# Attention softmax: exponent taken straight from the PSUM scores on the Scalar engine, with bias and accumulated row sums, and the Vector-engine steps around it

A Trainium2 kernel in raw Bass, reviewed for correctness before it was run.

## The reference

~~~python
import numpy as np
import jax
import jax.numpy as jnp
def _softmax(x, axis=-1):
    return jax.nn.softmax(x, axis=axis)
def _gelu(x):
    return jax.nn.gelu(x, approximate=True)
def _silu(x):
    return jax.nn.silu(x)
def _sigmoid(x):
    return jax.nn.sigmoid(x)
def _layernorm(x, axis=-1, eps=1e-05):
    m = jnp.mean(x, axis=axis, keepdims=True)
    v = jnp.var(x, axis=axis, keepdims=True)
    return (x - m) / jnp.sqrt(v + eps)
def _scatter_add(tgt, idx, src, axis=0):
    return tgt.at[idx].add(src)
def _segment_sum(src, seg, n):
    return jax.ops.segment_sum(src, seg, n)
kernel_name = 'mk_macaron_d1_jaxref_r8_7cb82f'
def setup_inputs(seed: int=0):
    np.random.seed(seed)
    _w = jnp.asarray
    def _L0_attn_setup():
        import jax, jax.numpy as jnp
        import numpy as np
        DIM = 128
        HEADS = 16
        HIDDEN = 512
        EPS_ATTN = 1e-06
        EPS_LN = 1e-05
        def layer_norm(x, g, b):
            mu = jnp.mean(x, axis=-1, keepdims=True)
            var = jnp.var(x, axis=-1, keepdims=True)
            return (x - mu) * jax.lax.rsqrt(var + EPS_LN) * g + b
        key = jax.random.key(seed)
        ks = jax.random.split(key, 8)
        s = 0.02
        return {'x': jax.random.normal(ks[0], (4, 512, DIM), jnp.float32), 'norm1_g': jnp.ones((DIM,), jnp.float32), 'norm1_b': jnp.zeros((DIM,), jnp.float32), 'qkv_w': jax.random.normal(ks[1], (3 * DIM, DIM), jnp.float32) * s, 'proj_w': jax.random.normal(ks[2], (DIM, DIM), jnp.float32) * s, 'proj_b': jnp.zeros((DIM,), jnp.float32), 'norm2_g': jnp.ones((DIM,), jnp.float32), 'norm2_b': jnp.zeros((DIM,), jnp.float32), 'fc1_w': jax.random.normal(ks[3], (HIDDEN, DIM), jnp.float32) * s, 'fc1_b': jnp.zeros((HIDDEN,), jnp.float32), 'fc2_w': jax.random.normal(ks[4], (DIM, HIDDEN), jnp.float32) * s, 'fc2_b': jnp.zeros((DIM,), jnp.float32)}
    _L0_attn_in = _L0_attn_setup()
    def _L0_ffn_setup():
        import jax, jax.numpy as jnp
        import numpy as np
        DIM = 128
        DEPTH = 6
        HEADS = 16
        DIM_HEAD = 64
        WINDOW = 32
        INNER = HEADS * DIM_HEAD
        DIM_INNER = int(DIM * 4 * 2 / 3)
        QK_SCALE = 8.0
        def shift_tokens(t):
            a, s = jnp.split(t, 2, -1)
            s = jnp.pad(s, ((0, 0), (1, 0), (0, 0)))[:, :-1]
            return jnp.concatenate([a, s], -1)
        def l2norm(t):
            return t / jnp.maximum(jnp.linalg.norm(t, axis=-1, keepdims=True), 1e-12)
        def rotate_half(x):
            x1, x2 = jnp.split(x, 2, -1)
            return jnp.concatenate([-x2, x1], -1)
        def rotary_tables(n):
            half = jnp.arange(0, DIM_HEAD, 2, dtype=jnp.float32)
            inv_freq = 1.0 / 10000.0 ** (half / DIM_HEAD)
            t = jnp.arange(n, dtype=jnp.float32)
            freqs = t[:, None] * inv_freq[None, :]
            freqs = jnp.concatenate([freqs, freqs], -1)
            base_scale = (half + 0.4 * DIM_HEAD) / (1.4 * DIM_HEAD)
            power = (t - n // 2) / (WINDOW // 2)
            scale = base_scale[None, :] ** power[:, None]
            scale = jnp.concatenate([scale, scale], -1)
            return (freqs, scale)
        def local_attention(q, k, v):
            b, h, n, d = q.shape
            w = WINDOW
            nw = n // w
            bq = q.reshape(b, h, nw, w, d)
            bk = k.reshape(b, h, nw, w, d)
            bv = v.reshape(b, h, nw, w, d)
            def look(t):
                p = jnp.pad(t, ((0, 0), (0, 0), (1, 0), (0, 0), (0, 0)))
                return jnp.concatenate([p[:, :, :nw], p[:, :, 1:]], axis=3)
            bk2, bv2 = (look(bk), look(bv))
            seq = jnp.arange(n).reshape(nw, w)
            seq_p = jnp.pad(seq, ((1, 0), (0, 0)), constant_values=-1)
            jt = jnp.concatenate([seq_p[:nw], seq_p[1:]], axis=1)
            it = seq[:, :, None]
            jb = jt[:, None, :]
            mask = (it < jb) | (it > jb + w) | (jb == -1)
            sim = jnp.einsum('bhwie,bhwje->bhwij', bq, bk2) * QK_SCALE
            sim = jnp.where(mask, -jnp.finfo(sim.dtype).max, sim)
            attn = jax.nn.softmax(sim, -1)
            out = jnp.einsum('bhwij,bhwje->bhwie', attn, bv2)
            return out.reshape(b, h, n, d)
        def attn_layer(x, Wqkv, qs, ksc, Wo):
            b, n, _ = x.shape
            qkv = x @ Wqkv
            q, k, v = jnp.split(qkv, 3, -1)
            sh = lambda t: t.reshape(b, n, HEADS, DIM_HEAD).transpose(0, 2, 1, 3)
            q, k, v = (sh(q), sh(k), sh(v))
            q = l2norm(q) * qs
            k = l2norm(k) * ksc
            freqs, scale = rotary_tables(n)
            cos, sin = (jnp.cos(freqs), jnp.sin(freqs))
            q = q * cos * scale + rotate_half(q) * sin * scale
            inv = 1.0 / scale
            k = k * cos * inv + rotate_half(k) * sin * inv
            out = local_attention(q, k, v)
            out = out.transpose(0, 2, 1, 3).reshape(b, n, INNER)
            return out @ Wo
        def ffn_layer(x, g, bln, W1, b1, W2, b2):
            mu = x.mean(-1, keepdims=True)
            var = ((x - mu) ** 2).mean(-1, keepdims=True)
            xn = (x - mu) / jnp.sqrt(var + 1e-05) * g + bln
            hg = xn @ W1 + b1
            a, gate = jnp.split(hg, 2, -1)
            return a * jax.nn.gelu(gate, approximate=False) @ W2 + b2
        key = jax.random.key(seed)
        ks = jax.random.split(key, 8)
        B, N = (2, 256)
        init = lambda k, shape: jax.random.normal(k, shape, jnp.float32) * 0.02
        return {'x': jax.random.normal(ks[0], (B, N, DIM), jnp.float32), 'Wqkv': init(ks[1], (DEPTH, DIM, 3 * INNER)), 'q_scale': jnp.ones((DEPTH, DIM_HEAD), jnp.float32), 'k_scale': jnp.ones((DEPTH, DIM_HEAD), jnp.float32), 'Wo': init(ks[2], (DEPTH, INNER, DIM)), 'ln_g': jnp.ones((DEPTH, DIM), jnp.float32), 'ln_b': jnp.zeros((DEPTH, DIM), jnp.float32), 'W1': init(ks[3], (DEPTH, DIM, 2 * DIM_INNER)), 'b1': jnp.zeros((DEPTH, 2 * DIM_INNER), jnp.float32), 'W2': init(ks[4], (DEPTH, DIM_INNER, DIM)), 'b2': jnp.zeros((DEPTH, DIM), jnp.float32)}
    _L0_ffn_in = _L0_ffn_setup()
    _d = {'L0_attn_x': _L0_attn_in['x'], 'L0_attn_norm1_g': _L0_attn_in['norm1_g'], 'L0_attn_norm1_b': _L0_attn_in['norm1_b'], 'L0_attn_qkv_w': _L0_attn_in['qkv_w'], 'L0_attn_proj_w': _L0_attn_in['proj_w'], 'L0_attn_proj_b': _L0_attn_in['proj_b'], 'L0_attn_norm2_g': _L0_attn_in['norm2_g'], 'L0_attn_norm2_b': _L0_attn_in['norm2_b'], 'L0_attn_fc1_w': _L0_attn_in['fc1_w'], 'L0_attn_fc1_b': _L0_attn_in['fc1_b'], 'L0_attn_fc2_w': _L0_attn_in['fc2_w'], 'L0_attn_fc2_b': _L0_attn_in['fc2_b'], 'L0_ffn_Wqkv': _L0_ffn_in['Wqkv'], 'L0_ffn_q_scale': _L0_ffn_in['q_scale'], 'L0_ffn_k_scale': _L0_ffn_in['k_scale'], 'L0_ffn_Wo': _L0_ffn_in['Wo'], 'L0_ffn_ln_g': _L0_ffn_in['ln_g'], 'L0_ffn_ln_b': _L0_ffn_in['ln_b'], 'L0_ffn_W1': _L0_ffn_in['W1'], 'L0_ffn_b1': _L0_ffn_in['b1'], 'L0_ffn_W2': _L0_ffn_in['W2'], 'L0_ffn_b2': _L0_ffn_in['b2']}
    _x0 = _d['L0_attn_x']
    _d['L0_attn_x'] = jax.random.normal(jax.random.fold_in(jax.random.key(seed), 1), (1, 2048, 128), dtype=_x0.dtype)
    del _x0
    return _d
def reference(L0_attn_x, L0_attn_norm1_g, L0_attn_norm1_b, L0_attn_qkv_w, L0_attn_proj_w, L0_attn_proj_b, L0_attn_norm2_g, L0_attn_norm2_b, L0_attn_fc1_w, L0_attn_fc1_b, L0_attn_fc2_w, L0_attn_fc2_b, L0_ffn_Wqkv, L0_ffn_q_scale, L0_ffn_k_scale, L0_ffn_Wo, L0_ffn_ln_g, L0_ffn_ln_b, L0_ffn_W1, L0_ffn_b1, L0_ffn_W2, L0_ffn_b2):
    def _L0_attn_ref(x, norm1_g, norm1_b, qkv_w, proj_w, proj_b, norm2_g, norm2_b, fc1_w, fc1_b, fc2_w, fc2_b):
        import jax, jax.numpy as jnp
        import numpy as np
        DIM = 128
        HEADS = 16
        HIDDEN = 512
        EPS_ATTN = 1e-06
        EPS_LN = 1e-05
        def layer_norm(x, g, b):
            mu = jnp.mean(x, axis=-1, keepdims=True)
            var = jnp.var(x, axis=-1, keepdims=True)
            return (x - mu) * jax.lax.rsqrt(var + EPS_LN) * g + b
        B, N, C = x.shape
        H = HEADS
        d = C // H
        h = layer_norm(x, norm1_g, norm1_b)
        qkv = jnp.einsum('bnc,oc->bno', h, qkv_w)
        qkv = qkv.reshape(B, N, 3, H, d)
        q = jnp.transpose(qkv[:, :, 0], (0, 2, 1, 3))
        k = jnp.transpose(qkv[:, :, 1], (0, 2, 1, 3))
        v = jnp.transpose(qkv[:, :, 2], (0, 2, 1, 3))
        q = jax.nn.elu(q) + 1.0
        k = jax.nn.elu(k) + 1.0
        kv = jnp.einsum('bhnd,bhne->bhde', k, v)
        ksum = jnp.sum(k, axis=2)
        z = 1.0 / (jnp.einsum('bhnd,bhd->bhn', q, ksum) + EPS_ATTN)
        attn_out = jnp.einsum('bhnd,bhde->bhne', q, kv) * z[..., None]
        attn_out = jnp.transpose(attn_out, (0, 2, 1, 3)).reshape(B, N, C)
        attn_out = jnp.einsum('bnc,oc->bno', attn_out, proj_w) + proj_b
        x = x + attn_out
        h = layer_norm(x, norm2_g, norm2_b)
        h = jax.nn.gelu(jnp.einsum('bnc,hc->bnh', h, fc1_w) + fc1_b, approximate=False)
        h = jnp.einsum('bnh,ch->bnc', h, fc2_w) + fc2_b
        return x + h
    def _L0_ffn_ref(x, Wqkv, q_scale, k_scale, Wo, ln_g, ln_b, W1, b1, W2, b2):
        import jax, jax.numpy as jnp
        import numpy as np
        DIM = 128
        DEPTH = 6
        HEADS = 16
        DIM_HEAD = 64
        WINDOW = 32
        INNER = HEADS * DIM_HEAD
        DIM_INNER = int(DIM * 4 * 2 / 3)
        QK_SCALE = 8.0
        def shift_tokens(t):
            a, s = jnp.split(t, 2, -1)
            s = jnp.pad(s, ((0, 0), (1, 0), (0, 0)))[:, :-1]
            return jnp.concatenate([a, s], -1)
        def l2norm(t):
            return t / jnp.maximum(jnp.linalg.norm(t, axis=-1, keepdims=True), 1e-12)
        def rotate_half(x):
            x1, x2 = jnp.split(x, 2, -1)
            return jnp.concatenate([-x2, x1], -1)
        def rotary_tables(n):
            half = jnp.arange(0, DIM_HEAD, 2, dtype=jnp.float32)
            inv_freq = 1.0 / 10000.0 ** (half / DIM_HEAD)
            t = jnp.arange(n, dtype=jnp.float32)
            freqs = t[:, None] * inv_freq[None, :]
            freqs = jnp.concatenate([freqs, freqs], -1)
            base_scale = (half + 0.4 * DIM_HEAD) / (1.4 * DIM_HEAD)
            power = (t - n // 2) / (WINDOW // 2)
            scale = base_scale[None, :] ** power[:, None]
            scale = jnp.concatenate([scale, scale], -1)
            return (freqs, scale)
        def local_attention(q, k, v):
            b, h, n, d = q.shape
            w = WINDOW
            nw = n // w
            bq = q.reshape(b, h, nw, w, d)
            bk = k.reshape(b, h, nw, w, d)
            bv = v.reshape(b, h, nw, w, d)
            def look(t):
                p = jnp.pad(t, ((0, 0), (0, 0), (1, 0), (0, 0), (0, 0)))
                return jnp.concatenate([p[:, :, :nw], p[:, :, 1:]], axis=3)
            bk2, bv2 = (look(bk), look(bv))
            seq = jnp.arange(n).reshape(nw, w)
            seq_p = jnp.pad(seq, ((1, 0), (0, 0)), constant_values=-1)
            jt = jnp.concatenate([seq_p[:nw], seq_p[1:]], axis=1)
            it = seq[:, :, None]
            jb = jt[:, None, :]
            mask = (it < jb) | (it > jb + w) | (jb == -1)
            sim = jnp.einsum('bhwie,bhwje->bhwij', bq, bk2) * QK_SCALE
            sim = jnp.where(mask, -jnp.finfo(sim.dtype).max, sim)
            attn = jax.nn.softmax(sim, -1)
            out = jnp.einsum('bhwij,bhwje->bhwie', attn, bv2)
            return out.reshape(b, h, n, d)
        def attn_layer(x, Wqkv, qs, ksc, Wo):
            b, n, _ = x.shape
            qkv = x @ Wqkv
            q, k, v = jnp.split(qkv, 3, -1)
            sh = lambda t: t.reshape(b, n, HEADS, DIM_HEAD).transpose(0, 2, 1, 3)
            q, k, v = (sh(q), sh(k), sh(v))
            q = l2norm(q) * qs
            k = l2norm(k) * ksc
            freqs, scale = rotary_tables(n)
            cos, sin = (jnp.cos(freqs), jnp.sin(freqs))
            q = q * cos * scale + rotate_half(q) * sin * scale
            inv = 1.0 / scale
            k = k * cos * inv + rotate_half(k) * sin * inv
            out = local_attention(q, k, v)
            out = out.transpose(0, 2, 1, 3).reshape(b, n, INNER)
            return out @ Wo
        def ffn_layer(x, g, bln, W1, b1, W2, b2):
            mu = x.mean(-1, keepdims=True)
            var = ((x - mu) ** 2).mean(-1, keepdims=True)
            xn = (x - mu) / jnp.sqrt(var + 1e-05) * g + bln
            hg = xn @ W1 + b1
            a, gate = jnp.split(hg, 2, -1)
            return a * jax.nn.gelu(gate, approximate=False) @ W2 + b2
        for i in range(DEPTH):
            x = attn_layer(shift_tokens(x), Wqkv[i], q_scale[i], k_scale[i], Wo[i]) + x
            x = ffn_layer(shift_tokens(x), ln_g[i], ln_b[i], W1[i], b1[i], W2[i], b2[i]) + x
        return x
    x = L0_attn_x
    x = x + 0.5 * _L0_ffn_ref(_layernorm(x, axis=-1), L0_ffn_Wqkv, L0_ffn_q_scale, L0_ffn_k_scale, L0_ffn_Wo, L0_ffn_ln_g, L0_ffn_ln_b, L0_ffn_W1, L0_ffn_b1, L0_ffn_W2, L0_ffn_b2)
    x = x + _L0_attn_ref(_layernorm(x, axis=-1), L0_attn_norm1_g, L0_attn_norm1_b, L0_attn_qkv_w, L0_attn_proj_w, L0_attn_proj_b, L0_attn_norm2_g, L0_attn_norm2_b, L0_attn_fc1_w, L0_attn_fc1_b, L0_attn_fc2_w, L0_attn_fc2_b)
    x = x + 0.5 * _L0_ffn_ref(_layernorm(x, axis=-1), L0_ffn_Wqkv, L0_ffn_q_scale, L0_ffn_k_scale, L0_ffn_Wo, L0_ffn_ln_g, L0_ffn_ln_b, L0_ffn_W1, L0_ffn_b1, L0_ffn_W2, L0_ffn_b2)
    return x
_drawn_inputs = setup_inputs
def setup_inputs(seed=0):
    import zlib
    import numpy as np
    out = dict(_drawn_inputs(seed))
    spreads = {'L0_attn_norm1_g': (1.0, 0.6),
     'L0_attn_norm1_b': (0.0, 0.8),
     'L0_attn_proj_b': (0.0, 0.463),
     'L0_attn_norm2_g': (1.0, 0.6),
     'L0_attn_norm2_b': (0.0, 2.0),
     'L0_attn_fc1_b': (0.0, 0.8),
     'L0_attn_fc2_b': (0.0, 0.488),
     'L0_ffn_q_scale': (1.0, 0.6),
     'L0_ffn_k_scale': (1.0, 0.6),
     'L0_ffn_ln_g': (1.0, 0.6),
     'L0_ffn_ln_b': (0.0, 0.8),
     'L0_ffn_b1': (0.0, 0.8),
     'L0_ffn_b2': (0.0, 0.1)}
    factors = {'L0_attn_qkv_w': 8.0,
     'L0_attn_proj_w': 8.0,
     'L0_ffn_W1': 3.649,
     'L0_ffn_W2': 3.584,
     'L0_attn_fc1_w': 2.785}
    for name, (base, spread) in spreads.items():
        noise = np.random.default_rng([zlib.crc32(name.encode()), seed]).standard_normal(out[name].shape)
        drawn = base * np.exp(spread * noise) if base else spread * noise
        out[name] = jnp.asarray(drawn.astype(out[name].dtype))
    for name, factor in factors.items():
        out[name] = (out[name] * factor).astype(out[name].dtype)
    return out
~~~

## The kernel before

This version passed the check below.

Parts that the change does not touch are left out, as marked.

~~~python
from contextlib import ExitStack
import numpy as np
import concourse.bass as bass
from concourse import mybir
F32 = mybir.dt.float32
F32R = mybir.dt.float32r
BF16 = mybir.dt.bfloat16
I32 = mybir.dt.int32
ALU = mybir.AluOpType
ACT = mybir.ActivationFunctionType
AX = mybir.AxisListType
P = 128
NTOK = 2048
CH = 16
GT = 512
NG = NTOK // GT
DEPTH = 6
HEADS = 16
DH = 64
NP_ = HEADS // 2
WIN = 32
NW = P // WIN
DI = 341
FT = [(0, 114), (114, 114), (228, 113)]
MH = 8
EPS = 1e-5
QK_SCALE = 8.0
MASKED = -1.0e30
RSQRT_MAGIC = float(0x5F3759DF)
RSQRT_UNIT = 1.5
RAW, TQ, TK, SB, OB = 0, 2, 3, 4, 6
CEN, VAR, RB, YB = 0, 1, 1, 7
HB = (4, 5, 2, 3)
S_G, S_B, S_B2, S_B1A, S_B1G, NSMALL = 0, 1, 2, 3, 6, 9
M_G1, M_B1, M_PB, M_G2, M_B2, M_FC2B, M_FC1B, NMSMALL = 0, 1, 2, 3, 4, 5, 6, 10
def shape_constants():
# ... lines 37 to 44 left out
    rot = np.concatenate(
        [RSQRT_UNIT * np.concatenate([cos, cos, -sin, sin], 1) * np.tile(s, 4) for s in (scale, 1.0 / scale)], 1)
    rot = rot.astype(np.float32).reshape(CH, P, 4 * DH).transpose(1, 0, 2)
    to_next = np.tile(base ** (P / (WIN // 2)), 4).astype(np.float32).reshape(P, 1)
# ... lines 49 to 62 left out
def build(nc, a, out):
    ctx = ExitStack()
    with ctx:
        def sb(name, shape, dt=F32):
            return ctx.enter_context(nc.sbuf_tensor(name, shape, dt))
        def sem(name):
            return ctx.enter_context(nc.semaphore(name))
        XR = sb("XR", [P, NTOK])
        XA = sb("XA", [P, NTOK + 1])
        XB = sb("XB", [P, NTOK + 1])
        ROT = sb("ROT", [P, CH, 4 * DH])
        NEXT = sb("NEXT", [P, 1])
        MASKF = sb("MASKF", [P, 2, 2 * WIN])
        MASK = sb("MASK", [P, 2, 2 * WIN], BF16)
        EYE = sb("EYE", [P, P])
        EYEB = sb("EYEB", [P, P], BF16)
        CENTER = sb("CENTER", [P, P])
        BLOCKS = sb("BLOCKS", [P, P])
        SPREAD = sb("SPREAD", [P, P])
        MEAN = sb("MEAN", [P, 1])
        WH = sb("WH", [P, 3 * HEADS * DH], F32R)
        WL = sb("WL", [P, 3 * HEADS * DH], F32R)
        WO = sb("WO", [P, NP_, P])
        QKS = sb("QKS", [P, 4 * DH])
        W1 = sb("W1", [P, 2 * DI])
        W2 = sb("W2", [P, 3, P])
        SMALL = sb("SMALL", [P, NSMALL])
        XH = sb("XH", [P, 2, P], F32R)
        XL = sb("XL", [P, 2, P], F32R)
        RAWQK = sb("RAWQK", [P, 2, HEADS, DH])
        SQ = sb("SQ", [P, 2, HEADS, DH])
        SS = sb("SS", [P, 2 * HEADS])
        NX = sb("NX", [P, 2 * HEADS])
        NU = sb("NU", [P, 2 * HEADS])
        RN = sb("RN", [P, 2, HEADS])
        TAB = sb("TAB", [P, 4 * DH])
        QN = sb("QN", [P, 2, HEADS, DH])
        U = sb("U", [P, 2, HEADS, DH])
        V = sb("V", [P, 2, HEADS, DH])
        QT = sb("QT", [P, 2, NP_, P])
        KT = sb("KT", [P, 2, NP_, WIN + P])
        MX = sb("MX", [P, HEADS])
        SM = sb("SM", [P, HEADS, 2 * WIN])
        SUM = sb("SUM", [P, HEADS])
        PR = sb("PR", [P, HEADS, 2 * WIN])
        PT = sb("PT", [P, NP_, P])
        VS = sb("VS", [P, 2, HEADS * DH])
        V2 = sb("V2", [P, 2, NW, NP_ * DH])
        ON = sb("ON", [P, HEADS, DH])
        OT = sb("OT", [P, NP_, P])
        XF = sb("XF", [P, GT])
        D2 = RAWQK[:, 0, 0:8, :].rearrange("p a b -> p (a b)")
        DG = RAWQK[:, 0, 8:16, :].rearrange("p a b -> p (a b)")
        DIAG = RAWQK[:, 1, 0:8, :].rearrange("p a b -> p (a b)")
        V4 = sb("V4", [P, 4])
        NX4 = sb("NX4", [P, 4])
        NU4 = sb("NU4", [P, 4])
        R4 = sb("R4", [P, 4])
        XN = sb("XN", [P, NG, GT])
        gb_ = QT[:, :, :, :].rearrange("p a b c -> p (a b c)")
        ht_ = KT[:, :, :, :].rearrange("p a b c -> p (a b c)")
        GB = gb_[:, 0:3 * GT].rearrange("p (i t) -> p i t", t=GT)
        HT = ht_[:, 0:4 * GT].rearrange("p (i t) -> p i t", t=GT)
        W_IN = [U[:, 0], U[:, 1], V[:, 0]]
        W_IN = [w.rearrange("p a b -> p (a b)") for w in W_IN]
        DG4 = U[:, :, :, :].rearrange("p a b c -> p (a b c)").rearrange("p (g t) -> p g t", t=GT)
        v_flat = V[:, :, :, :].rearrange("p a b c -> p (a b c)")
        D2M = v_flat[:, 0:2 * GT].rearrange("p (g t) -> p g t", t=GT)
        DIAGM = v_flat[:, 2 * GT:4 * GT].rearrange("p (g t) -> p g t", t=GT)
        HTM = (HT, DG4)
        XIO = QN[:, :, :, :].rearrange("p a b c -> p (a b c)").rearrange("p (c d) -> p c d", d=P)
        WQM = sb("WQM", [P, P])
        WKVM = sb("WKVM", [P, 2 * P])
        PROJ = sb("PROJ", [P, P])
        FC1 = sb("FC1", [P, 4 * P])
        FC2 = sb("FC2", [P, 4, P])
        MSMALL = sb("MSMALL", [P, NMSMALL])
        QB = QT[:, :, :, :].rearrange("p a b c -> p (a b c)")
        EL = SQ[:, :, :, :].rearrange("p a b c -> p (a b c)").rearrange("p (g t) -> p g t", t=GT)
        K4 = SM[:, :, :].rearrange("p a b -> p (a b)")[:, 0:GT].rearrange("p (j d) -> p j d", d=P)
        VX = sb("VX", [P, 4, P + 1])
        KVM = PR[:, 0:2, :].rearrange("p a b -> p (a b)")
        KSM = PR[:, 2:4, :].rearrange("p a b -> p (a b)")
        KS1 = sb("KS1", [P, 1])
        PS = ctx.enter_context(nc.psum_tensor("PS", [P, 8, 512], F32))
        consts = sem("consts"); init = sem("init"); cast = sem("cast")
        attn_w = sem("attn_w"); ffn_w = sem("ffn_w"); mid_w = sem("mid_w")
        w_in = sem("w_in"); w_high = sem("w_high"); w_split = sem("w_split"); xs_high = sem("xs_high"); xs_ready = sem("xs_ready"); tab_ready = sem("tab_ready")
        raw_q = sem("raw_q"); raw_k = sem("raw_k"); raw_v = sem("raw_v")
        sq_q = sem("sq_q"); sq_k = sem("sq_k"); v_evac = sem("v_evac")
        cp_q = sem("cp_q"); cp_k = sem("cp_k"); ptev0 = sem("ptev0"); raw_v0 = sem("raw_v0"); v0_evac = sem("v0_evac")
        qn_ready = sem("qn_ready"); u_q = sem("u_q"); u_k = sem("u_k"); rot_q = sem("rot_q"); vv_ready = sem("vv_ready"); rot_ready = sem("rot_ready")
        t0_ready = sem("t0_ready"); t1_ready = sem("t1_ready")
        tevq = sem("tevq"); tevq1 = sem("tevq1"); tev0 = sem("tev0"); tev1 = sem("tev1"); halo_ready = sem("halo_ready")
        s_ready = sem("s_ready"); sm_ready = sem("sm_ready"); e_ready = sem("e_ready")
        rs_ready = sem("rs_ready"); on_ready = sem("on_ready"); to_ready = sem("to_ready")
        pt_ready = sem("pt_ready"); ptev = sem("ptev")
        v2_even = sem("v2_even"); v2_odd = sem("v2_odd")
        o_ready = sem("o_ready"); otev = sem("otev"); wo_ready = sem("wo_ready"); xb_ready = sem("xb_ready")
        xa_ready = sem("xa_ready")
        xf_ready = sem("xf_ready"); cen_ready = sem("cen_ready"); d2_ready = sem("d2_ready")
        dg_ready = sem("dg_ready"); var_ready = sem("var_ready"); r4_ready = sem("r4_ready")
        diag_ready = sem("diag_ready"); rb_ready = sem("rb_ready"); ln_done = sem("ln_done")
        h_ready = sem("h_ready"); gelu_ready = sem("gelu_ready"); ht_ready = sem("ht_ready"); y_ready = sem("y_ready")
        m_cen = sem("m_cen"); m_d2 = sem("m_d2"); m_dg = sem("m_dg"); m_var = sem("m_var"); m_r = sem("m_r")
        m_diag = sem("m_diag"); m_rb = sem("m_rb"); m_ln = sem("m_ln")
        x_in = sem("x_in"); xt_ready = sem("xt_ready"); xr_ready = sem("xr_ready")
        mq_ready = sem("mq_ready"); mkv_ready = sem("mkv_ready"); el_q = sem("el_q"); el_k = sem("el_k")
        ex_q = sem("ex_q"); ex_k = sem("ex_k"); mq_done = sem("mq_done"); k4_ready = sem("k4_ready")
        vx_ready = sem("vx_ready"); kv_ready = sem("kv_ready"); kvm_ready = sem("kvm_ready")
        num_ready = sem("num_ready"); ao_ready = sem("ao_ready"); proj_ready = sem("proj_ready")
        x1_ready = sem("x1_ready"); mh_ready = sem("mh_ready"); mg_ready = sem("mg_ready")
        my_ready = sem("my_ready"); xr_mid = sem("xr_mid"); xr_half = sem("xr_half")
        o_t = sem("o_t"); o_c = sem("o_c"); stored = sem("stored")
        def val(eng, x):
            return x if isinstance(x, int) else eng.snap(x)
# ... lines 179 to 181 left out
        V2_INC = 16 * V2_DMAS
        def split(ap):
            return ap.rearrange("p (r j) d -> p r j d", r=2)
        def paired(ap):
            return ap.rearrange("p (j r) d -> p r j d", r=2)
        def per_dim(ap, n):
            return ap.unsqueeze(1).unsqueeze(1).broadcast_to([P, 2, NP_, n])
        def rep(ap, shape, axis):
            return ap.unsqueeze(axis).broadcast_to(shape)
        def stages(i):
# ... lines 192 to 248 left out
        def _(pe):
# ... lines 250 to 334 left out
            def step(p, i, c, v2, within=None, part=None):
# ... lines 336 to 371 left out
                if cc:
                    score(p, range(6, 8)).then_inc(s_ready, 1)
                if d:
                    pe.wait_ge(otev, c(-2))
                    for h in range(NP_):
                        mm = pe.matmul(PS[:, OB, 0:P], WO[:, h, :], OT[:, h, :], start=(h == 0), stop=(h == NP_ - 1))
                    mm.then_inc(wo_ready, 1)
                if within and cc:
                    within()
                if b:
                    pe.wait_ge(rot_q, c(0))
                    turn_qk(0, [0])
                    pe.wait_ge(rot_ready, c(0))
                    turn_qk(0, [1]).then_inc(t0_ready, 1)
                if a:
                    pe.wait_ge(cp_k, c(1))
                    project(2, p, 0).then_inc(raw_v0, 1)
                if b:
                    pe.wait_ge(halo_ready, c(0))
                    if past(i, 2):
                        pe.wait_ge(sm_ready, c(-1))
                    for r in range(2):
                        pe.matmul(PS[:, SB + r, :], EYEB[:, :],
                                  rep(MASK[:, 1 if isinstance(i, int) and i == 1 else 0, :], [P, NP_, 2 * WIN], 1),
                                  start=True, stop=False, skip_group_check=True)
                    pe.wait_ge(tevq, c(0))
                    turn_qk(1, [0])
                    pe.wait_ge(tev0, c(0))
                    turn_qk(1, [1]).then_inc(t1_ready, 1)
                    score(q, range(0, 2))
                if cc:
                    pe.wait_ge(e_ready, c(-1))
                    pe.wait_ge(v2_odd if p else v2_even, v2(-2))
                    if b:
                        pe.wait_ge(tevq1, c(0))
                    turn(lambda j: PR[:, 2 * j:2 * j + 2, :].rearrange("p r k -> p (r k)"), both[:4])
                    if b:
                        pe.wait_ge(tev1, c(0))
                    turn(lambda j: PR[:, 2 * j:2 * j + 2, :].rearrange("p r k -> p (r k)"), both[4:]).then_inc(pt_ready, 1)
                if b:
                    score(q, range(2, 4))
# ... lines 413 to 422 left out
            def norm_before(inv, lay, g):
                L = val(pe, lay * 4 + lncount(inv))
                if g == 0:
                    pe.wait_ge(v_evac, val(pe, lay * CH + (inv * DEPTH + 1) * CH))
                else:
                    ln_spread(val(pe, L + (g - 1)))
                if g < 3:
                    pe.wait_ge(ptev, val(pe, lay * CH + (inv * DEPTH * CH + CH + g - 2)))
                ln_center(val(pe, L + g), XF[:, :], xf_ready, val(pe, lay * 4 + (inv * DEPTH * 4 + g + 1)))
            def hidden(inv, lay, g, tiles):
                G3 = lay * 12 + inv * DEPTH * 12
                for t in tiles:
                    gate, n = t < 3, t % 3
                    if g == 0 and t < 4:
                        if t == 2:
                            pe.wait_ge(xb_ready, val(pe, lay * CH + (inv * DEPTH + 1) * CH))
                    elif t in (1, 2):
                        pe.wait_ge(ht_ready, val(pe, G3 + (3 * g - 3 + t)))
                    elif t == 0:
                        pe.wait_ge(gelu_ready, val(pe, G3 + 3 * g))
                    elif t == 3:
                        pe.wait_ge(ht_ready, val(pe, G3 + 3 * g))
                    else:
                        pe.wait_ge(gelu_ready, val(pe, G3 + (3 * g + t - 3)))
                    at, rows = FT[n]
                    at += DI if gate else 0
                    pe.matmul(PS[0:rows, HB[(6 * g + t) % 4], :], W1[:, at:at + rows], XN[:, g, :],
                              start=True, stop=True).then_inc(h_ready, 1)
            def norm_within(inv, lay, g):
                ln_var(val(pe, lay * 4 + (lncount(inv) + g)))
                if g == 2:
                    pe.wait_ge(ffn_w, val(pe, lay * (16 * F_DMAS) + (inv * DEPTH + 1) * 16 * F_DMAS))
                    pe.wait_ge(sm_ready, val(pe, lay * CH + (inv * DEPTH + 1) * CH))
                    pe.wait_ge(ln_done, val(pe, lay * 4 + (lncount(inv) + 1)))
                    hidden(inv, lay, 0, range(0, 2))
            def ffn(inv, lay, start_next):
                L = val(pe, lay * 4 + (lncount(inv) + 0))
                G = val(pe, lay * 4 + inv * DEPTH * 4)
                G3 = val(pe, lay * 12 + inv * DEPTH * 12)
                hidden(inv, lay, 0, range(2, 3))
                norm_before(inv, lay, NG - 1)
                hidden(inv, lay, 0, range(3, 6))
                ln_var(val(pe, L + (NG - 1)))
                for g in range(NG):
                    if g + 1 < NG:
                        pe.wait_ge(ln_done, val(pe, L + (g + 2)))
                        hidden(inv, lay, g + 1, range(0, 3))
                    if g > 0:
                        if g == 1:
                            pe.wait_ge(ln_done, val(pe, L + NG))
                        start_next(g - 1)
# ... lines 474 to 553 left out
        def _(act):
            def ln(v, scale):
                act.wait_ge(cen_ready, val(act, v + 1))
                act.activation(D2, PS[:, CEN, :], ACT.Square).then_inc(d2_ready, 1)
                act.wait_ge(ln_done, v)
                act.activation(DG, PS[:, CEN, :], ACT.Copy, scale=scale).then_inc(dg_ready, 1)
            act.wait_ge(consts, 16 * 6)
            act.activation(MASK[:, :, :], MASKF[:, :, :], ACT.Copy)
            act.activation(EYEB[:, :], EYE[:, :], ACT.Copy).then_inc(cast, 1)
            for b in range(4):
                act.wait_ge(xt_ready, b + 1)
                act.activation(XR[:, b * GT:(b + 1) * GT], PS[:, b, :], ACT.Copy).then_inc(xr_ready, 1)
            def attn_start(inv, lay):
                act.wait_ge(init, 5)
                act.wait_ge(xa_ready, val(act, lay * 4 + (inv * DEPTH * 4 + 1 + 4 * inv)))
                act.wait_ge(ln_done, val(act, lay * 4 + lncount(inv)))
            def step(p, i, c, v2, within=None, part=None):
# ... lines 571 to 581 left out
                def evac(g, ready, done, done_q=None):
                    act.wait_ge(ready, c(0))
                    ins = act.activation(QT[:, q, 4 * g:4 * g + 4, :], PS[:, TQ, :].rearrange("p (j t) -> p j t", t=P), ACT.Copy)
                    if done_q is not None:
                        ins.then_inc(done_q, 1)
                    act.activation(KT[:, q, 4 * g:4 * g + 4, WIN:], PS[:, TK, :].rearrange("p (j t) -> p j t", t=P),
                                   ACT.Copy).then_inc(done, 1)
# ... lines 589 to 599 left out
                        shift(P, 1)
                    else:
                        keep_values(0)
                        keep_values(1)
                    return
                if a:
                    if past(i, 1):
                        act.wait_ge(qn_ready, c(0))
                    raw(0, raw_q, cp_q, sq_q)
                if d:
                    act.wait_ge(to_ready, c(-2))
                    act.activation(OT[:, :, :].rearrange("p (b j) t -> p b (j t)", b=2), PS[:, TQ:TQ + 2, :],
                                   ACT.Copy).then_inc(otev, 1)
                if a:
                    raw(1, raw_k, cp_k, sq_k)
                if b:
                    evac(0, t0_ready, tev0, tevq)
                if cc:
                    act.wait_ge(sm_ready, c(-1))
                    if past(i, 3):
                        act.wait_ge(pt_ready, c(-2))
                        act.wait_ge(rs_ready, c(-2))
                    act.activation(paired(PR[:, :, :]), split(SM[:, :, :]), ACT.Exp,
                                   scale=QK_SCALE).then_inc(e_ready, 1)
                if b:
                    evac(1, t1_ready, tev1, tevq1)
                    if past(i, 2):
                        act.wait_ge(s_ready, c(-1))
                    act.wait_ge(tev1, c(0))
                    act.activation(KT[:, p, :, 0:WIN], KT[:, q, :, P:P + WIN], ACT.Copy,
                                   scale=NEXT[:, :]).then_inc(halo_ready, 1)
                if cc:
                    act.wait_ge(pt_ready, c(-1))
                    act.activation(PT[:, 0:4, :].rearrange("p j t -> p (j t)"), PS[:, TQ, :], ACT.Copy).then_inc(ptev0, 1)
                    act.activation(PT[:, 4:8, :].rearrange("p j t -> p (j t)"), PS[:, TK, :], ACT.Copy).then_inc(ptev, 1)
                if a and not (isinstance(i, int) and i == CH - 1):
                    if past(i, 1):
                        act.wait_ge(raw_v, c(0))
                    shift(i * P + P, q)
                if a:
                    if past(i, 2):
                        act.wait_ge(v2_odd if p else v2_even, v2(-2))
# ... lines 642 to 645 left out
            def norm_before(inv, lay, g):
                L = val(act, lay * 4 + lncount(inv))
                if g == 0:
                    act.wait_ge(ffn_w, val(act, lay * (16 * F_DMAS) + (inv * DEPTH + 1) * 16 * F_DMAS))
                    act.wait_ge(qn_ready, val(act, lay * CH + (inv * DEPTH + 1) * CH))
                else:
                    act.wait_ge(cen_ready, val(act, L + g))
                act.wait_ge(xb_ready, val(act, lay * CH + (inv * DEPTH * CH + 4 * g + 4)))
                at = g * GT
                act.activation(XF[0:DH, :], XB[0:DH, at + 1:at + 1 + GT], ACT.Copy)
                act.activation(XF[DH:P, :], XB[DH:P, at:at + GT], ACT.Copy).then_inc(xf_ready, 1)
                ln(val(act, L + g), SMALL[:, S_G:S_G + 1])
            def norm_within(inv, lay, g):
                pass
            def ffn(inv, lay, start_next):
# ... lines 661 to 663 left out
                for g in range(NG):
                    if g == 2:
                        start_next(0)
                    for n, (_, rows) in enumerate(FT):
# ... lines 668 to 670 left out
                        act.activation(GB[0:rows, n, :], PS[0:rows, HB[(6 * g + n) % 4], :], ACT.Gelu,
                                       bias=SMALL[0:rows, S_B1G + n:S_B1G + n + 1]).then_inc(gelu_ready, 1)
                    if g > 1:
                        start_next(g - 1)
                start_next(3)
            stack = layers(act, step, attn_start, ffn, norm_before, norm_within, parts=4)
            def norm_all(b, scale):
                for g in range(NG):
                    n = 4 * b + g
# ... lines 680 to 683 left out
                    if b > 0:
                        act.wait_ge(m_ln, n - 3)
                    act.activation(DG4[:, g, :], PS[:, 2 * (n % 2), :], ACT.Copy, scale=scale).then_inc(m_dg, 1)
            act.wait_ge(w_split, 3)
            norm_all(0, 1.0)
# ... lines 689 to 693 left out
            for g in range(NG):
                a = 2 * (g % 2)
                act.wait_ge(el_q, g + 1)
                act.activation(EL[:, a, :], EL[:, a, :], ACT.Exp).then_inc(ex_q, 1)
                act.wait_ge(mkv_ready, g + 1)
                if g > 0:
# ... lines 700 to 702 left out
                act.wait_ge(el_k, g + 1)
                act.activation(EL[:, a + 1, :], EL[:, a + 1, :], ACT.Exp).then_inc(ex_k, 1)
            norm_all(3, MSMALL[:, M_G2:M_G2 + 1])
            for g in range(NG):
                for n in range(4):
# ... lines 708 to 710 left out
                    act.activation(HTM[g % 2][:, n, :], PS[:, 3 + n, :], ACT.Gelu,
                                   bias=MSMALL[:, M_FC1B + n:M_FC1B + n + 1]).then_inc(mg_ready, 1)
            norm_all(4, 1.0)
            stack(1)
# ... lines 715 to 719 left out
        def _(dve):
# ... lines 721 to 725 left out
            dve.memset(VS[:, 1, :], 0.0).then_inc(o_ready, 2)
            dve.memset(KT[:, 0, :, 0:WIN], 0.0).then_inc(halo_ready, 1)
            for first in (cen_ready, d2_ready, dg_ready, var_ready, r4_ready, diag_ready, rb_ready, ln_done):
                dve.engine_nop().then_inc(first, 1)
# ... lines 730 to 753 left out
            def ln_rstd(v):
                dve.wait_ge(var_ready, value(v, 1))
                dve.tensor_copy(V4[:, :], PS[:, VAR, 0:4])
                dve.drain()
                rsqrt(R4[:, :], V4[:, :], NX4[:, :], NU4[:, :], EPS, ALU.add).then_inc(r4_ready, 1)
                dve.drain()
            def ln_diag(v):
                dve.wait_ge(rb_ready, v)
                for j in range(4):
                    ins = dve.tensor_scalar(DIAG[:, j * P:(j + 1) * P], EYE[:, :], R4[:, j:j + 1], None, ALU.mult)
                ins.then_inc(diag_ready, 1)
            def ln_apply(v, o, bias):
                dve.wait_ge(rb_ready, value(v, 1))
                dve.wait_ge(dg_ready, value(v, 1))
                dve.tensor_tensor(o, DG, PS[:, RB, :], ALU.mult)
                dve.drain()
                dve.tensor_scalar(o, o, bias, None, ALU.add).then_inc(ln_done, 1)
            def attn_start(inv, lay):
                pass
            def normalise(i, c):
# ... lines 774 to 778 left out
                for k in range(2):
                    ins = dve.tensor_tensor(QN[:, k], RAWQK[:, k], rep(RN[:, k, :], [P, HEADS, DH], 2), ALU.mult)
                ins.then_inc(qn_ready, 1)
            def rotate(k, n):
                if k == 0:
                    dve.wait_ge(tab_ready, n)
                dve.tensor_tensor(paired(U[:, k]), split(QN[:, k]), per_dim(TAB[:, 2 * k * DH:(2 * k + 1) * DH], DH),
                                  ALU.mult).then_inc((u_q, u_k)[k], 1)
            def step(p, i, c, v2, within=None, part=None):
                a, b, cc, d = stages(i)
                def rest(k, at, buf):
# ... lines 790 to 792 left out
                    dve.tensor_tensor(XL[DH:P, buf, :], XA[DH:P, bass.ds(at, P)], XH[DH:P, buf, :].bitcast(F32),
                                      ALU.subtract).then_inc(xs_ready, 1)
                def sum_squares(k):
                    dve.wait_ge((sq_q, sq_k)[k], c(1))
                    dve.tensor_reduce(SS[:, k * HEADS:(k + 1) * HEADS], SQ[:, k], AX.X, ALU.add)
                if part is not None:
# ... lines 799 to 806 left out
                    else:
                        dve.drain()
                        rotate(0, c(1))
                    return
                if d:
                    dve.wait_ge(o_ready, c(0))
                    rsum = SUM[:, :].rearrange("p (j r) -> p r j", r=2).unsqueeze(3).broadcast_to([P, 2, NP_, DH])
                    dve.tensor_tensor(split(ON[:, :, :]), PS[:, OB:OB + 2, :].rearrange("p r (j d) -> p r j d", d=DH),
                                      rsum, ALU.mult).then_inc(on_ready, 1)
                if b:
                    rotate(1, None)
                if within and not cc:
                    within()
                if a:
                    sum_squares(0)
                if cc:
                    dve.wait_ge(s_ready, c(-1))
                    sc = PS[:, SB:SB + 2, :].rearrange("p b (j k) -> p (b j) k", k=2 * WIN)
                    dve.tensor_reduce(MX[:, :], sc, AX.X, ALU.max)
                    dve.drain()
                    dve.tensor_tensor(SM[:, :, :], sc, rep(MX[:, :], [P, HEADS, 2 * WIN], 2),
                                      ALU.subtract).then_inc(sm_ready, 1)
                if a:
                    sum_squares(1)
                if d:
                    dve.wait_ge(wo_ready, c(-2))
                    at = (i - 3) * P + 1
                    dve.tensor_tensor(XB[:, bass.ds(at, P)], PS[:, OB, 0:P], XA[:, bass.ds(at, P)],
                                      ALU.add).then_inc(xb_ready, 1)
                if within and cc:
                    within()
                if a:
                    normalise(i, c)
                if a and not (isinstance(i, int) and i == CH - 1):
                    rest(2, i * P + P, 1 - p)
                if cc:
                    dve.wait_ge(e_ready, c(-1))
                    dve.tensor_reduce(SUM[:, :], PR[:, :, :], AX.X, ALU.add)
                if a or cc:
                    dve.drain()
                if cc:
                    dve.reciprocal(SUM[:, :], SUM[:, :]).then_inc(rs_ready, 1)
                if a:
                    if past(i, 1):
                        dve.wait_ge(rot_ready, c(0))
                    rotate(0, c(1))
                if cc:
                    dve.drain()
            def norm_before(inv, lay, g):
                if g == 0:
                    dve.wait_ge(ffn_w, val(dve, lay * (16 * F_DMAS) + (inv * DEPTH + 1) * 16 * F_DMAS))
                else:
                    ln_apply(val(dve, lay * 4 + (lncount(inv) + g - 1)), XN[:, g - 1, :], SMALL[:, S_B:S_B + 1])
            def norm_within(inv, lay, g):
                v = val(dve, lay * 4 + (lncount(inv) + g))
                ln_rstd(v)
                ln_diag(v)
            def ffn(inv, lay, start_next):
                G = val(dve, lay * 4 + inv * DEPTH * 4)
# ... lines 866 to 868 left out
                for g in range(NG):
                    for n, (_, rows) in enumerate(FT):
# ... lines 871 to 874 left out
                        dve.scalar_tensor_tensor(HT[0:rows, n, :], PS[0:rows, HB[(6 * g + n + 3) % 4], :],
                                                 SMALL[0:rows, S_B1A + n:S_B1A + n + 1], GB[0:rows, n, :],
                                                 ALU.add, ALU.mult).then_inc(ht_ready, 1)
                    if g == 0:
                        norm_within(inv, lay, NG - 1)
# ... lines 880 to 883 left out
                    dve.scalar_tensor_tensor(XA[:, s], PS[:, YB, :], SMALL[:, S_B2:S_B2 + 1], XB[:, s],
                                             ALU.add, ALU.add).then_inc(xa_ready, 1)
                    if g == 0:
                        norm_before(inv, lay, NG)
                start_next(3)
            stack = layers(dve, step, attn_start, ffn, norm_before, norm_within, parts=4)
            def norm_all(b, o, bias=None, done=None):
                dve.wait_ge(m_var, 4 * b + 4)
                dve.tensor_copy(SS[:, 0:16], PS[:, VAR, 0:16])
                dve.drain()
                r = RN[:, 0, :]
                rsqrt(r, SS[:, 0:16], NX[:, 0:16], NU[:, 0:16], EPS, ALU.add).then_inc(m_r, 1)
                dve.drain()
                def apply(g):
# ... lines 898 to 901 left out
                    if bias is not None:
                        dve.drain()
                        ins = dve.tensor_scalar(o(g), o(g), bias, None, ALU.add)
                    ins.then_inc(m_ln, 1)
                    if done is not None:
                        dve.engine_nop().then_inc(done, 1)
                for g in range(NG):
# ... lines 909 to 911 left out
                    for j in range(4):
                        ins = dve.tensor_scalar(DIAGM[:, n % 2, j * P:(j + 1) * P], EYE[:, :],
                                                r[:, 4 * g + j:4 * g + j + 1], None, ALU.mult)
                    ins.then_inc(m_diag, 1)
                    if g > 0:
                        apply(g - 1)
# ... lines 918 to 920 left out
            def add_half():
                for g in range(NG):
                    r = XR[:, g * GT:(g + 1) * GT]
                    dve.scalar_tensor_tensor(r, XA[:, 1 + g * GT:1 + (g + 1) * GT], 0.5, r,
                                             ALU.mult, ALU.add).then_inc(xr_half, 1)
            dve.wait_ge(consts, 16 * 6)
            norm_all(0, lambda g: group(XA, g, 1), done=xa_ready)
# ... lines 928 to 934 left out
            for g in range(NG):
# ... lines 936 to 942 left out
                dve.wait_ge(ex_q, g + 1)
                dve.scalar_tensor_tensor(group(QB, g), PS[:, a, :], 0.0, eq, ALU.max, ALU.add).then_inc(mq_done, 1)
                dve.wait_ge(ex_k, g + 1)
                if g > 0:
                    dve.wait_ge(kv_ready, g)
                dve.scalar_tensor_tensor(K4, keys, 0.0, ek, ALU.max, ALU.add).then_inc(k4_ready, 1)
            dve.drain()
            dve.wait_ge(kv_ready, NG)
            dve.tensor_copy(KS1[:, :], PS[:, 7, P:P + 1])
            dve.tensor_tensor(KVM, PS[:, 7, 0:P], BLOCKS[:, :], ALU.mult)
            dve.drain()
            dve.tensor_scalar(KSM, BLOCKS[:, :], KS1[:, :], None, ALU.mult).then_inc(kvm_ready, 1)
            def add_projected(g):
                dve.wait_ge(proj_ready, g + 1)
                dve.scalar_tensor_tensor(group(XB, g, 1), PS[:, 2 * (g % 2), :], MSMALL[:, M_PB:M_PB + 1],
                                         group(XB, g, 1), ALU.add, ALU.add).then_inc(x1_ready, 1)
            for g in range(NG):
                den = XF[:, :]
# ... lines 961 to 964 left out
                dve.drain()
                dve.tensor_tensor(EL[:, g % 2, :], PS[:, 3 + 2 * (g % 2), :], den, ALU.mult).then_inc(ao_ready, 1)
                dve.drain()
                if g > 0:
# ... lines 969 to 971 left out
            for g in range(NG):
# ... lines 973 to 975 left out
                dve.drain()
                dve.tensor_tensor(group(XR, g), group(XR, g), x, ALU.add).then_inc(xr_mid, 1)
            norm_all(4, lambda g: group(XA, g, 1), done=xa_ready)
            stack(1)
# ... lines 980 to 982 left out
        def _(pool):
            pool.wait_ge(consts, 16 * 6)
            def split_weights(number, base):
                pool.wait_ge(w_in, number)
                for k in range(3):
                    w = slice(k * HEADS * DH, (k + 1) * HEADS * DH)
                    pool.tensor_tensor(WH[:, w], W_IN[k], XB[:, 0:1].broadcast_to([P, HEADS * DH]),
                                       ALU.add).then_inc(w_high, 1)
                    pool.wait_ge(w_high, base(k + 1))
                    pool.tensor_tensor(WL[:, w], W_IN[k], WH[:, w].bitcast(F32), ALU.subtract).then_inc(w_split, 1)
            pool.wait_ge(init, 5)
            split_weights(16 * W_DMAS, lambda k: k)
            def attn_start(inv, lay):
                pool.wait_ge(attn_w, pool.snap(lay * (16 * A_DMAS) + (inv * DEPTH + 1) * 16 * A_DMAS))
            def step(p, i, c, v2, within=None, part=None):
# ... lines 998 to 1001 left out
                rot = ROT[:, bass.ds(i, 1), :].rearrange("p a b -> p (a b)")
                pool.tensor_tensor(TAB[:, :], rot, QKS[:, :], ALU.mult).then_inc(tab_ready, 1)
                pool.wait_ge(tab_ready, c(1))
                pool.wait_ge(qn_ready, c(1))
# ... lines 1006 to 1008 left out
                for k in range(2):
                    for h in range(2):
                        t = TAB[:, (2 * k + 1) * DH + h * half:(2 * k + 1) * DH + (h + 1) * half]
                        ins = pool.tensor_tensor(paired(V[:, k])[:, :, :, h * half:(h + 1) * half],
                                                 split(QN[:, k])[:, :, :, (1 - h) * half:(2 - h) * half],
                                                 per_dim(t, half), ALU.mult)
                ins.then_inc(vv_ready, 1)
                pool.wait_ge(u_q, c(1))
                pool.wait_ge(vv_ready, c(1))
                pool.tensor_tensor(V[:, 0], V[:, 0], U[:, 0], ALU.add).then_inc(rot_q, 1)
                pool.wait_ge(u_k, c(1))
                pool.tensor_tensor(V[:, 1], V[:, 1], U[:, 1], ALU.add).then_inc(rot_ready, 1)
            def ffn(inv, lay, start_next):
                split_weights(pool.snap(lay * (16 * W_DMAS) + (inv * DEPTH + 2) * 16 * W_DMAS),
# ... lines 1023 to 1027 left out
        def _(sp):
# ... lines 1029 to 1060 left out
            def step(p, i, c, v2, within=None, part=None):
# ... lines 1062 to 1066 left out
                for r in range(2):
                    cols = slice(r * 512, (r + 1) * 512)
                    for w in range(NW):
                        own = VS[WIN * w:WIN * (w + 1), p, cols]
                        before = VS[WIN * (w - 1):WIN * w, p, cols] if w else VS[P - WIN:P, 1 - p, cols]
                        sp.dma_start(V2[DH * r:DH * r + WIN, p, w, :], before).then_inc(done, 16)
                        sp.dma_start(V2[DH * r + WIN:DH * (r + 1), p, w, :], own).then_inc(done, 16)
            def ffn(inv, lay, start_next):
                sp.wait_ge(init, 5)
                sp.wait_ge(t1_ready, sp.snap(lay * CH + (inv * DEPTH + 1) * CH))
                load_projections(lay + 1)
                sp.wait_ge(init, 5)
                sp.wait_ge(xb_ready, sp.snap(lay * CH + (inv * DEPTH + 1) * CH))
                load_attn(lay + 1)
            sp.wait_ge(init, 5)
# ... lines 1082 to 1092 left out
def kernel(**inputs):
# ... lines 1094 to 1124 left out
    aps = {n: nc.dram_tensor(n, v.shape, mybir.dt.from_np(v.dtype), kind="ExternalInput").ap() for n, v in arrays.items()}
    out = nc.dram_tensor("out", (1, NTOK, P), F32, kind="ExternalOutput").ap()
# ... lines 1127 to 1130 left out
~~~

## The change

The windowed-attention softmax used three full-width Vector passes per chunk: a maximum, a subtraction into `SM`, and a sum over `PR`. The new version keeps only the maximum on the Vector engine and turns it into a small bias, `NB = -QK_SCALE * MX`. The Scalar engine then runs one `Exp` per head directly on the score banks, applying scale and bias and producing each row sum in `SUM` through `accum_out`. `SM` disappears, `K4` gets its own buffer, and the score banks are released to the next chunk on `e_ready` instead of `sm_ready`.

~~~diff
--- before.py
+++ after.py
@@ -101,9 +101,10 @@
         V = sb("V", [P, 2, HEADS, DH])
         QT = sb("QT", [P, 2, NP_, P])
         KT = sb("KT", [P, 2, NP_, WIN + P])
         MX = sb("MX", [P, HEADS])
-        SM = sb("SM", [P, HEADS, 2 * WIN])
+        NB = sb("NB", [P, HEADS])
+        K4S = sb("K4S", [P, GT])
         SUM = sb("SUM", [P, HEADS])
         PR = sb("PR", [P, HEADS, 2 * WIN])
         PT = sb("PT", [P, NP_, P])
         VS = sb("VS", [P, 2, HEADS * DH])
@@ -138,9 +139,9 @@
         FC2 = sb("FC2", [P, 4, P])
         MSMALL = sb("MSMALL", [P, NMSMALL])
         QB = QT[:, :, :, :].rearrange("p a b c -> p (a b c)")
         EL = SQ[:, :, :, :].rearrange("p a b c -> p (a b c)").rearrange("p (g t) -> p g t", t=GT)
-        K4 = SM[:, :, :].rearrange("p a b -> p (a b)")[:, 0:GT].rearrange("p (j d) -> p j d", d=P)
+        K4 = K4S[:, :].rearrange("p (j d) -> p j d", d=P)
         VX = sb("VX", [P, 4, P + 1])
         KVM = PR[:, 0:2, :].rearrange("p a b -> p (a b)")
         KSM = PR[:, 2:4, :].rearrange("p a b -> p (a b)")
         KS1 = sb("KS1", [P, 1])
@@ -153,9 +154,9 @@
         cp_q = sem("cp_q"); cp_k = sem("cp_k"); ptev0 = sem("ptev0"); raw_v0 = sem("raw_v0"); v0_evac = sem("v0_evac")
         qn_ready = sem("qn_ready"); u_q = sem("u_q"); u_k = sem("u_k"); rot_q = sem("rot_q"); vv_ready = sem("vv_ready"); rot_ready = sem("rot_ready")
         t0_ready = sem("t0_ready"); t1_ready = sem("t1_ready")
         tevq = sem("tevq"); tevq1 = sem("tevq1"); tev0 = sem("tev0"); tev1 = sem("tev1"); halo_ready = sem("halo_ready")
-        s_ready = sem("s_ready"); sm_ready = sem("sm_ready"); e_ready = sem("e_ready")
+        s_ready = sem("s_ready"); nb_ready = sem("nb_ready"); e_ready = sem("e_ready")
         rs_ready = sem("rs_ready"); on_ready = sem("on_ready"); to_ready = sem("to_ready")
         pt_ready = sem("pt_ready"); ptev = sem("ptev")
         v2_even = sem("v2_even"); v2_odd = sem("v2_odd")
         o_ready = sem("o_ready"); otev = sem("otev"); wo_ready = sem("wo_ready"); xb_ready = sem("xb_ready")
@@ -388,9 +389,9 @@
                     project(2, p, 0).then_inc(raw_v0, 1)
                 if b:
                     pe.wait_ge(halo_ready, c(0))
                     if past(i, 2):
-                        pe.wait_ge(sm_ready, c(-1))
+                        pe.wait_ge(e_ready, c(-1))
                     for r in range(2):
                         pe.matmul(PS[:, SB + r, :], EYEB[:, :],
                                   rep(MASK[:, 1 if isinstance(i, int) and i == 1 else 0, :], [P, NP_, 2 * WIN], 1),
                                   start=True, stop=False, skip_group_check=True)
@@ -451,9 +452,9 @@
             def norm_within(inv, lay, g):
                 ln_var(val(pe, lay * 4 + (lncount(inv) + g)))
                 if g == 2:
                     pe.wait_ge(ffn_w, val(pe, lay * (16 * F_DMAS) + (inv * DEPTH + 1) * 16 * F_DMAS))
-                    pe.wait_ge(sm_ready, val(pe, lay * CH + (inv * DEPTH + 1) * CH))
+                    pe.wait_ge(e_ready, val(pe, lay * CH + (inv * DEPTH + 1) * CH))
                     pe.wait_ge(ln_done, val(pe, lay * 4 + (lncount(inv) + 1)))
                     hidden(inv, lay, 0, range(0, 2))
             def ffn(inv, lay, start_next):
                 L = val(pe, lay * 4 + (lncount(inv) + 0))
@@ -614,14 +615,18 @@
                     raw(1, raw_k, cp_k, sq_k)
                 if b:
                     evac(0, t0_ready, tev0, tevq)
                 if cc:
-                    act.wait_ge(sm_ready, c(-1))
+                    act.wait_ge(nb_ready, c(-1))
                     if past(i, 3):
                         act.wait_ge(pt_ready, c(-2))
                         act.wait_ge(rs_ready, c(-2))
-                    act.activation(paired(PR[:, :, :]), split(SM[:, :, :]), ACT.Exp,
-                                   scale=QK_SCALE).then_inc(e_ready, 1)
+                    for h in range(HEADS):
+                        r, j = h % 2, h // 2
+                        ins = act.activation(PR[:, h, :], PS[:, SB + r, j * 2 * WIN:(j + 1) * 2 * WIN], ACT.Exp,
+                                             bias=NB[:, r * NP_ + j:r * NP_ + j + 1], scale=QK_SCALE,
+                                             accum_out=SUM[:, h:h + 1])
+                    ins.then_inc(e_ready, 1)
                 if b:
                     evac(1, t1_ready, tev1, tevq1)
                     if past(i, 2):
                         act.wait_ge(s_ready, c(-1))
@@ -823,10 +828,9 @@
                     dve.wait_ge(s_ready, c(-1))
                     sc = PS[:, SB:SB + 2, :].rearrange("p b (j k) -> p (b j) k", k=2 * WIN)
                     dve.tensor_reduce(MX[:, :], sc, AX.X, ALU.max)
                     dve.drain()
-                    dve.tensor_tensor(SM[:, :, :], sc, rep(MX[:, :], [P, HEADS, 2 * WIN], 2),
-                                      ALU.subtract).then_inc(sm_ready, 1)
+                    dve.tensor_scalar(NB[:, :], MX[:, :], -QK_SCALE, None, ALU.mult).then_inc(nb_ready, 1)
                 if a:
                     sum_squares(1)
                 if d:
                     dve.wait_ge(wo_ready, c(-2))
@@ -840,11 +844,8 @@
                 if a and not (isinstance(i, int) and i == CH - 1):
                     rest(2, i * P + P, 1 - p)
                 if cc:
                     dve.wait_ge(e_ready, c(-1))
-                    dve.tensor_reduce(SUM[:, :], PR[:, :, :], AX.X, ALU.add)
-                if a or cc:
-                    dve.drain()
                 if cc:
                     dve.reciprocal(SUM[:, :], SUM[:, :]).then_inc(rs_ready, 1)
                 if a:
                     if past(i, 1):
~~~

## The check

The check is the build for the chip, then a run in the instruction-level simulator with its race detector on. The run must end, and the outputs must be finite and agree with the reference within bounds. The ways it can end:

A. it passes
B. a data race: two accesses to the same memory (SBUF, PSUM or DRAM) that nothing orders, a PSUM bank conflict among them
C. a semaphore race: a wait that different increments can meet, or an increment or clear that is not ordered with a wait and can change what the wait sees
D. deadlock or hang: instructions wait on each other for ever, whether the build finds the cycle, the simulator stops, or the run times out
E. NaN or inf turns up in an output or on the way
F. wrong values: finite, but they differ from the reference by more than the check allows
G. a read of memory that was never written or still holds another tile's data, or an access out of bounds
H. the build refuses the kernel: no space, an operand or instruction that the hardware rules do not allow, or a check of the builder such as low-precision accumulation
I. the chip stops the program with an error

## The review, before the run

**Removed drain (least trusted).** The end of the Vector step loses the row-sum `tensor_reduce` and also `if a or cc: dve.drain()`. With the reduce gone, `SUM` needs no drain before the reciprocal. The condition `a or cc` shows that the drain also served stage `a`, which has no `SUM` work.

In stage `a`, `normalise(i, c)` writes `QN[:, 0]` and `QN[:, 1]` and ends with `ins.then_inc(qn_ready, 1)`. Later in the same step `rotate(0, c(1))` reads `split(QN[:, 0])`. The old drain stood between the two.

Each wait left between them was checked for an indirect order:
- `dve.wait_ge(e_ready, c(-1))` concerns chunk i-2. The Scalar engine reaches that exp having waited only for `qn_ready` at `c(0)`, the previous chunk.
- `dve.wait_ge(rot_ready, c(0))` is the previous chunk's rotation.
- `tab_ready` at `c(1)` is raised by Pool on its `TAB` multiply, before `pool.wait_ge(qn_ready, c(1))`.
- `rest` shows only XL subtractions. Its hidden lines have room for little beyond a wait on the Scalar engine's shift, which does not follow this chunk's `qn_ready`.

None of them carries the QN write. The Trainium skill's page "VectorE: DVE Perf Modes" says program order does not make a same-engine read-after-write safe. An intervening op can hide this on silicon, but a detector needs an ordering edge. The kernel treats it that way throughout: the `part` path has `dve.drain()` directly before `rotate(0, c(1))`, and the Scalar engine waits on its own `tev1` before reading KT.

Step 1 is worse, because it has `a` and `b` but not `cc`. Its trailing `if cc: dve.drain()` is skipped, so `rotate(1, None)` at the top of step 2 also reads `QN[:, 1]` with no drain since `normalise`. From step 2 on the trailing drain covers `rotate(1)`, but `rotate(0)` stays exposed in every step with `a`.

**SUM.** The Scalar engine now writes it, while the ON multiply of chunk i-3 reads the old reciprocals. That multiply comes first in step i, then the drain after the maximum, then `nb_ready`. The exps wait for `nb_ready`, so this is safe. The reciprocal waits for `e_ready`, and the trailing `cc` drain covers the ON read in the next step. A small risk is whether the last increment covers the accumulator write.

**NB and MX.** A drain separates MX from NB. NB is rewritten only after Vector has waited for the previous `e_ready`. Safe.

**Score banks 4 and 5.** Vector's reading ends before `nb_ready`. PE now waits for `e_ready` at `c(-1)` before the mask matmul. The FFN tiles in banks 4 and 5 wait for the full count of 16 per layer. Safe.

**PR.** The overwrite still waits for `pt_ready` and `rs_ready` at `c(-2)`.

**Deadlock.** In step i PE raises `s_ready` and `t0_ready` before waiting for `e_ready`. Scalar needs `t0_ready`, `nb_ready`, counts from the earlier step, and `raw_q`, `to_ready` and `raw_k`, which PE also raises before that wait. Vector raises `nb_ready` without needing later PE work. The `ptev` waits put `norm_within` with g == 2 after the last exp step. No cycle.

**Counts.** `nb_ready` and `e_ready` each rise once per chunk, matching the old `sm_ready`. Only the last of the 16 activations increments.

**Layout.** Head h = 2j + r reads bank `SB + r`, columns 64j to 64j+63, with bias column 8r + j. That matches `(b j)` in `sc`. `PR[:, h]` and `SUM[:, h]` keep the old order.

**Numerics.** The bias is an exact factor of 8 times the maximum, so the top element gives exp(0). Masked scores are near -8e30 after scaling, finite, and give 0.

**K4S** holds 512 columns and replaces the first 512 of SM. Space falls overall.

Chances: A 9%, B 81%, C 1%, D 2%, E 1%, F 2%, G 1%, H 3%, I 0%.

Forecast: B.

## The result

The version failed with a data race.

~~~text
RaceCondition: Single-core race (core 0)
READ(QN) without proper synchronization with prior op WRITE(QN) which is DVE instruction #86, but this READ is only synchronized with DVE instructions through #85.
Prior Instruction I-10528 : DVE TensorTensor wait:S[vv_ready]>=R[DVE_tmp_10525] out=[dt.float32@QN_set:[[2048, 128], [1, 1024]]] in=[dt.float32@RAWQK_set:[[2048, 128], [1, 1024]], dt.float32@RN_set:[[32, 128], [1, 16], [0, 64]]] op=AluOpType.mult 
Current Instruction I-10537 : DVE TensorTensor wait:S[tab_ready]>=R[DVE_tmp_10497] out=[dt.float32@U_set:[[2048, 128], [64, 2], [128, 8], [1, 64]]] in=[dt.float32@QN_set:[[2048, 128], [1, 1024]], dt.float32@TAB_set:[[256, 128], [0, 2], [0, 8], [1, 64]]] op=AluOpType.mult  update:S[u_q]++1
~~~

## The repair

A later version passed the same check. Against the failing version:

~~~diff
--- before.py
+++ after.py
@@ -839,18 +839,20 @@
                                       ALU.add).then_inc(xb_ready, 1)
                 if within and cc:
                     within()
                 if a:
                     normalise(i, c)
                 if a and not (isinstance(i, int) and i == CH - 1):
                     rest(2, i * P + P, 1 - p)
                 if cc:
                     dve.wait_ge(e_ready, c(-1))
+                if a or cc:
+                    dve.drain()
                 if cc:
                     dve.reciprocal(SUM[:, :], SUM[:, :]).then_inc(rs_ready, 1)
                 if a:
                     if past(i, 1):
                         dve.wait_ge(rot_ready, c(0))
                     rotate(0, c(1))
                 if cc:
                     dve.drain()
             def norm_before(inv, lay, g):
~~~

## Why

The change removes three lines at the end of the Vector engine's `step`. Two of them do separate work:

- `dve.tensor_reduce(SUM[:, :], PR[:, :, :], AX.X, ALU.add)`, now done by the Scalar engine's `accum_out=SUM[:, h:h + 1]`.
- `if a or cc:` with `dve.drain()`.

The drain had at least two uses. It ordered the sum before the reciprocal, which is no longer needed because another engine writes `SUM` and `dve.wait_ge(e_ready, c(-1))` orders it. It also stood between the writes of `QN` and the read of `QN` in the same step. That second use did not go away.

The order of events in a step with `a` is this:

1. `normalise(i, c)` issues `dve.tensor_tensor(QN[:, k], RAWQK[:, k], ...)` for k = 0 and 1, and the second increments `qn_ready`.
2. `rest` may issue its subtractions, and with `cc` the reciprocal follows.
3. `rotate(0, c(1))` reads `split(QN[:, 0])` and writes `U[:, 0]`.

The message matches these lines. I-10528 multiplies `RAWQK` by a broadcast `RN` into 1024 elements of `QN`, which is `normalise`. I-10537 multiplies 1024 elements of `QN` by `TAB` into `U` and updates `u_q`, which only `rotate` with k = 0 does. The offsets are not printed, but a read of `QN[:, 0]` that conflicts with the write makes it the k = 0 multiply.

The read is ordered only through Vector instruction #85, and the write is #86. Nothing executed between the two counts as ordering. The one wait printed on I-10537 is `tab_ready`. Pool raises it on its `TAB` multiply, before its own `pool.wait_ge(qn_ready, c(1))`, so it says nothing about this chunk's `QN`. The Vector engine increments `qn_ready`, but no printed line makes it wait on that semaphore before `rotate(0, c(1))`. The `part` path is not the place, because it has a `dve.drain()` just before its `rotate(0, c(1))`.

The repair puts `if a or cc:` and `dve.drain()` back after the `e_ready` wait and before the reciprocal. In every step with `a`, a drain again stands between `normalise` and `rotate(0, c(1))`. It also stands before the next step's `rotate(1, None)`, which reads `QN[:, 1]`. This is a cure: a drain makes the engine finish its earlier work, so the read truly follows the write. Nothing else differs between the failing and the passing version, so the other parts of the change (`NB`, `K4S`, `accum_out`, and `e_ready` in place of `sm_ready`) pass this check once that drain is back.

Only the `a` half of the condition is needed by the message. In a step with `cc` and without `a`, `QN` is not written and `SUM` comes from the Scalar engine. A drain under `if a:` alone, or a Vector wait on `qn_ready` before `rotate(0, c(1))`, should serve too; both are not run.

The evidence does not settle which step was caught, because the waits hold register values and the instruction numbers cannot be counted from the lines shown. It also does not show whether `rotate(1, None)` after a step without `cc` would have been reported, since only this one race is shown.

## On a chip

The Trainium skill's page "VectorE: DVE Perf Modes" reports stale same-engine reads on trn2 when nothing orders two consecutive Vector instructions, but says one intervening Vector op removed the effect. Here the k = 1 multiply always stands between the `QN[:, 0]` write and its read, so wrong data is not certain on a chip; the page's measurements are not a guarantee, and no chip run is shown.

## The review in hindsight

The review named the cause and the letter. The deciding step was reading the condition of the removed line: "The condition `a or cc` shows that the drain also served stage `a`, which has no `SUM` work." From there it looked for what stage `a` writes and reads on the Vector engine, found `QN`, and tested each remaining wait for an indirect order. Its point that `tab_ready` is raised before Pool waits for `qn_ready` fits the message: `tab_ready` is the wait printed on the reading instruction, and it did not order the write.

Its remark that step 1 is worse, because `rotate(1, None)` would also be exposed, is a fair reading but was not tested by the run. Its closings on the score banks, deadlock and numerics agree with the repaired version, which passed with those parts unchanged. Its view that `SUM` needs no drain before the reciprocal was not tested by that pass, since the repair puts a drain there.

## What to carry to other kernels

When a change deletes an instruction together with the drain after it, list every earlier write and read on that engine that the drain completed, beyond those the deleted instruction made. A guard wider than the deleted work, such as `a or cc` around a `cc` sum, is a sign that the drain has a second user. A semaphore that an engine increments does not order that engine's own later read unless some wait leads back from it; check whether the semaphore of each wait in between is raised by something that itself waited for the write in question.
